# A change to a kernel

A Trainium2 kernel in raw Bass. Each change is traced through the code before it is run; then its result is given, and at the end why.

## The inputs

From the reference program:

~~~python
kernel_name = 'mk_metaformer_d2_conv_nhwc768_r4_4c4161'
~~~

The reference program's inputs, by name, type and shape:

~~~text
x: float32 [8, 16, 16, 192]
L0_conv_qkv_w: float32 [576, 192]
L0_conv_qkv_b: float32 [576]
L0_conv_proj_w: float32 [192, 192]
L0_conv_proj_b: float32 [192]
L0_conv_rel_pos_h: float32 [27, 16]
L0_conv_rel_pos_w: float32 [27, 16]
L0_ffn_in_weight: float32 [768, 192]
L0_ffn_in_bias: float32 [768]
L0_ffn_out_weight: float32 [768, 192]
L1_conv_w1: complex64 [4, 48, 48]
L1_conv_b1: complex64 [4, 48]
L1_conv_w2: complex64 [4, 48, 48]
L1_conv_b2: complex64 [4, 48]
L1_conv_Wb: float32 [192, 192]
L1_conv_bb: float32 [192]
L1_ffn_gate_w: float32 [8, 192]
L1_ffn_w1: float32 [8, 192, 768]
L1_ffn_b1: float32 [8, 768]
L1_ffn_w2: float32 [8, 768, 192]
L1_ffn_b2: float32 [8, 192]
~~~

## The kernel

This version passes the check below. Parts that the changes do not touch are left out, as marked.

~~~python
from contextlib import ExitStack
import concourse.bass as bass
from concourse import mybir
F32 = mybir.dt.float32
BF16 = mybir.dt.bfloat16
I32 = mybir.dt.int32
ALU = mybir.AluOpType
ACT = mybir.ActivationFunctionType
X = mybir.AxisListType.X
ds = bass.ds
P = 128
NIMG = 8
SIDE = 16
TOK = SIDE * SIDE
NTOK = NIMG * TOK
NT = NTOK // P
D = 192
C = 96
WS = 14
WIN = WS * WS
NH = 12
HD = 16
NPAIR = NH // 2
MAINC = WS * SIDE
EDGE = TOK - WIN
PAD0 = P
PAD1 = WIN - PAD0
KBLK = TOK + PAD1
KCOLS = PAD0 + NIMG * KBLK
HALF = 64
KROWS = HALF + 48
# ... lines 32 to 35 left out
HT = HID // P
FREQ = SIDE * (SIDE // 2 + 1)
FT = FREQ // 2
NE = 8
NTILE = 39
# ... lines 41 to 53 left out
MAX_BANKS = (0, 1, 7)
SCORE_BANKS = (2, 3, 4)
LINKS = 31
EARLY = 9
INVERT_AT = 2
TURN_AT = 6
REL_BANKS = ((0, 1, 7, 4), (5, 6, 2, 3), (4, 2, 3, 5), (6, 4, 2, 3))
# ... lines 61 to 65 left out
def metaformer(nc, a, out):
    with ExitStack() as ctx:
        def sb(name, shape, dt=F32, stack=ctx):
            return stack.enter_context(nc.sbuf_tensor(name, shape, dt))
        def sem(name):
            return ctx.enter_context(nc.semaphore(name))
        def dram(name, shape, dt=F32):
            return nc.dram_tensor(name, shape, dt, kind="Internal").ap()
        ps = ctx.enter_context(nc.psum_tensor("ps", [P, 8, 512], F32))
        q_d = [dram(f"q_d{k}", (D, NTOK), dt) for k, dt in enumerate((F32, BF16))]
        k_d = [dram(f"k_d{k}", (D, KCOLS), dt) for k, dt in enumerate((F32, BF16))]
        rel_d = [[dram(f"rel{r}_d{k}", (NH * WS, NTOK), dt) for r in "hw"] for k, dt in enumerate((F32, BF16))]
        o_d = dram("o_d", (D, NTOK))
        xs_d = dram("xs_d", (FREE + P, DX))
        x = sb("x", [P, NT, D])
        ident = sb("ident", [P, P])
        stat = sb("stat", [P, NT, 6])
        mv = sb("mv", [P, NT, 2])
        rstd = sb("rstd", [P, NT])
        spare = sb("spare", [1, 16])
        att = ExitStack()
        v_all = sb("v_all", [P, 2 * NIMG + NIMG + 1, D], stack=att)
        bv = sb("bv", [P, D], stack=att)
        vp = sb("vp", [P, 2, 2 * NIMG + NIMG + 1, 2, 32], stack=att)
        qa = sb("qa", [KROWS, 2, NTOK], stack=att)
        qb = sb("qb", [KROWS, 2, NTOK], BF16, stack=att)
        ka = sb("ka", [KROWS, 2, KCOLS], stack=att)
        kb = sb("kb", [KROWS, 2, KCOLS], BF16, stack=att)
        negm = sb("negm", [P, 2, 32], stack=att)
        nege = sb("nege", [P, 2, 8], stack=att)
        mrow = sb("mrow", [16, 2, WIN], stack=att)
        erow = sb("erow", [8, 2, P], stack=att)
# ... lines 98 to 107 stand in the diff
        rel4 = sb("rel4", [P, 2, WS, 4 * WS], stack=pre)
        rels = sb("rels", [8 * WS, 2, NTOK], stack=pre)
        xt1 = sb("xt1", [P, NIMG, 2, KBLK], stack=pre)
        wqkv = sb("wqkv", [P, WQKV], stack=pre)
        lowr = sb("lowr", [8 * WS, 2, NTOK], BF16, stack=pre)
        pre.close()
        pt = sb("pt", [98, 8, 2 * WIN], stack=att)
        pte = sb("pte", [P, 2, 2, NIMG * EDGE], stack=att)
        ot = sb("ot", [P, 2, 512], stack=att)
        ott = sb("ott", [P, 512], stack=att)
        onr = sb("onr", [P, 512], stack=att)
        rinv = sb("rinv", [P, 16], stack=att)
        att.close()
        def memory(offset, end):
            pos = [offset]
            def place(name, shape, dt=F32):
                t = nc.alloc_sbuf_tensor_at(name, shape, dt, offset=pos[0])
                size = 4
                for n in shape[1:]:
# ... lines 127 to 141 left out
        ao = up("ao", [C + 1, 2, NTOK])
# ... lines 143 to 148 left out
        idft = up("idft", [FT, 2, 2, TOK])
# ... lines 150 to 152 left out
        xnp = up("xnp", [P, 4, 4, HALF])
# ... lines 154 to 171 left out
        places = down("places", [P, NT])
# ... lines 173 to 189 left out
        add_wait = down("add_wait_i", [P, 40], I32)
        wrow = down("wrow", [P, 2])
        rows3 = down("rows3", [P, 4, DX])
        carry4 = down("carry4", [1, 1])
        xtm = down("xtm", [C, 2, 512])
        xst = down("xst", [P, 2, 2, P])
# ... lines 196 to 204 stand in the diff
                 "n_stat n_aggr n_var n_sd n_inv g_n g_t g_xt g_ps gchain g_exp g_both g_col g_rank g_run g_slot g_tab sc0 sc1 "
                 "tchain free_in res_out0 res_out1 "
                 "xs_in0 xs_in1 xs_in2 xs_in3 e_t e_xt e_wc e_h e_g e_y e_yb e_place e_wd e_w e_ys added0 added1")
        s = {n: sem(n) for n in names.split()}
        from_one = ("o_ok t_exp pv o_out res t4 f_ps "
                    "a_x a_y2 a_out e_ys").split()
        block = ctx.enter_context(nc.Block())
        def rel_done(eng, r):
            eng.wait_ge(s[("relh_ok", "relw_ok")[r % 2]], (8, 5, 16, 11)[r])
        def keys_stored(eng):
# ... lines 215 to 220 stand in the diff
        def rel_copies(eng, copy, r):
            kind = r % 2
            out_ = rels[:, kind, :].rearrange("p (b t) -> p b t", b=NIMG)
            for j in range(4):
                eng.wait_ge(s["rel_ps"], 4 * r + j + 1)
                bank = ps[0:8 * WS, REL_BANKS[r][j], :]
                if kind == 0:
                    rows = bank.rearrange("p (r x) -> p r x", r=4)
                    n = NIMG * WS
                    copy(out_[:, :, 4 * WS * j:4 * WS * (j + 1)].rearrange("p b (r w) -> p r b w", r=4),
                         rows[:, :, 0:n].rearrange("p r (b w) -> p r b w", b=NIMG), "relh_ok")
                    copy(out_[:, :, MAINC + 8 * j:MAINC + 8 * (j + 1)].rearrange("p b (r w) -> p r b w", r=4),
                         rows[:, :, n:P].rearrange("p r (b w) -> p r b w", b=NIMG), "relh_ok")
                else:
                    cols = bank.rearrange("p (r b h) -> p r b h", r=4, b=NIMG)
                    full = out_[:, :, 0:MAINC].rearrange("p b (h w) -> p w b h", w=WS)
                    if j < 3:
                        copy(full[:, 4 * j:4 * j + 4], cols, "relw_ok")
                    else:
                        copy(full[:, 12:14], cols[:, 0:2], "relw_ok")
                        copy(out_[:, :, MAINC:].rearrange("p b (h w) -> p w b h", w=2), cols[:, 2:4], "relw_ok")
        def last_rel_copies(eng, copy, r):
            kind = r % 2
            eng.wait_ge(s[f"rel_out{kind}"], 32)
            for j in range(4):
                jj, g = j // 2, j % 2
                out_ = rels[0:4 * WS, kind, g * NTOK // 2:(g + 1) * NTOK // 2].rearrange("p (b t) -> p b t", b=4)
                eng.wait_ge(s["rel_ps"], 4 * r + j + 1)
                bank = ps[0:4 * WS, REL_BANKS[r][j], :]
                if kind == 0:
                    rows = bank.rearrange("p (r x) -> p r x", r=8)
                    n = 4 * WS
                    copy(out_[:, :, 8 * WS * jj:8 * WS * (jj + 1)].rearrange("p b (r w) -> p r b w", r=8),
                         rows[:, :, 0:n].rearrange("p r (b w) -> p r b w", b=4), "relh_ok")
                    copy(out_[:, :, MAINC + 16 * jj:MAINC + 16 * (jj + 1)].rearrange("p b (r w) -> p r b w", r=8),
                         rows[:, :, n:HALF].rearrange("p r (b w) -> p r b w", b=4), "relh_ok")
                else:
                    cols = bank.rearrange("p (r b h) -> p r b h", r=8, b=4)
                    full = out_[:, :, 0:MAINC].rearrange("p b (h w) -> p w b h", w=WS)
                    if jj == 0:
                        copy(full[:, 0:8], cols, "relw_ok")
                    else:
                        copy(full[:, 8:14], cols[:, 0:6], "relw_ok")
                        copy(out_[:, :, MAINC:].rearrange("p b (h w) -> p w b h", w=2), cols[:, 6:8], "relw_ok")
        def key_cols(b):
            return PAD0 + b * KBLK
        def head(e):
            return slice(e * HALF, e * HALF + AUG)
        def gate_bank(group):
            return 6 if group == GROUPS - 1 else 0
        def rank_bank(group):
            return 7 if group == GROUPS - 1 else 5
        @block.sync
        def _(sp):
            for name in from_one:
                sp.sem_inc(s[name], 1)
# ... lines 277 to 291 stand in the diff
                sp.dma_start(k_d[low][P:D, 0:PAD0], pad[0:HALF, 1, :]).then_inc(s["kp_out"], 16)
            for i in range(NIMG):
                u = i % 2
                cols = slice(PAD0 + i * KBLK, PAD0 + (i + 1) * KBLK)
                sp.wait_ge(s["k1_low"], 2 * i + 2)
                for low, src in enumerate((kst, lowk)):
                    sp.dma_start(k_d[low][0:P, cols], src[:, u, 0, :]).then_inc(s[f"k1_out{u}"], 16)
                    sp.dma_start(k_d[low][P:D, cols], src[last_heads(i, True), u, 1, :]).then_inc(s[f"k1_out{u}"], 16)
            sp.dma_start(xs_d[FREE:, :], a["free_rows"]).then_inc(s["free_in"], 16)
            def store_rels(r):
                kind, rows = r % 2, (slice(0, 8 * WS), slice(8 * WS, 12 * WS))[r // 2]
                n = rows.stop - rows.start
                rel_done(sp, r)
                sp.dma_start(rel_d[0][kind][rows, :], rels[0:n, kind, :]).then_inc(s[f"rel_out{kind}"], 16)
                sp.wait_ge(s[f"low_ok{r}"], 1)
                sp.dma_start(rel_d[1][kind][rows, :], lowr[0:n, kind, :]).then_inc(s[f"rel_out{kind}"], 16)
            def load_pair(p, n, low, queries_keys=True, positions=True):
                Q, K = (qb, kb) if low else (qa, ka)
                for e in range(2):
                    r = e * HALF
                    sq = s[("lb" if low else "lf") + str(n)]
                    if queries_keys:
                        sp.dma_start(Q[r:r + HD, n, :], q_d[low][ds(HD * e + 2 * HD * p, HD), :]).then_inc(sq, 16)
                        sp.dma_start(K[r:r + HD, n, :], k_d[low][ds(HD * e + 2 * HD * p, HD), :]).then_inc(sq, 16)
                    if positions:
                        for kind in range(2):
                            sp.dma_start(Q[r + HD + WS * kind:r + HD + WS * (kind + 1), n, :],
                                         rel_d[low][kind][ds(WS * e + 2 * WS * p, WS), :]).then_inc(sq, 16)
            def max_rows(p, n):
                sp.wait_ge(s["m_row_ok"], 2 * p + 2)
                for e in range(2):
                    r = e * HALF + AUG - 1
                    row = qa[r:r + 1, n, :].rearrange("o (b t) -> o b t", b=NIMG)[:, :, 0:WIN]
                    sp.dma_start(row, mrow[8 * e:8 * e + 8, n, :]).then_inc(s["m_in"], 16)
                    row = qa[r:r + 1, n, :].rearrange("o (bp par t) -> o bp par t", bp=NIMG // 2, par=2)
                    sp.dma_start(row[:, :, :, WIN:],
# ... lines 328 to 336 stand in the diff
                    first = e * HALF + HD + WS * kind
                    sp.dma_start(qb[first:first + WS, 0, :], lowr[WS * e:WS * e + WS, kind, :]
                                 ).then_inc(s["lb0"], 16)
            store_rels(0)
# ... lines 341 to 348 stand in the diff
            load_pair(1, 1, 0)
            load_pair(2, 0, 1)
            for k in range(2):
                sp.wait_ge(s[f"rel_out{k}"], 64)
            def store_outputs(p, to_dram):
                sp.wait_ge(s["o_ok"], 1 + 2 * p + 2)
                for par in range(2):
                    for e in range(2):
                        r = HALF * par + 32 * e
                        src = ot[r:r + HD, :, :].rearrange("p k t -> p (k t)").rearrange("p (bp t) -> p bp t", bp=4)
                        if to_dram:
                            dst = o_d[HD * e + 2 * HD * p:HD * e + 2 * HD * p + HD, :]
                        else:
                            first = HD * e + 2 * HD * p - C
                            dst = ao[first:first + HD, 1, :]
                        dst = dst.rearrange("p (bp t) -> p bp t", bp=4)
                        sp.dma_start(dst[:, :, TOK * par:TOK * par + TOK], src).then_inc(s["o_out"], 16)
            for p in range(NPAIR - 1):
                n = p % 2
                if p > 0:
                    sp.wait_ge(s["t_ps"], 20 * p)
                    load_pair(p + 1, 1 - n, 0)
                    store_outputs(p - 1, True)
                max_rows(p + 1, 1 - n)
                if p + 3 < NPAIR:
                    sp.wait_ge(s["m_ps"], 20 * (p + 1) + 20)
                    load_pair(p + 3, 1 - n, 1)
# ... lines 376 to 379 left out
            for k in range(2):
                sp.wait_ge(s["o_ok"], 1 + 2 * (NPAIR - 1) + k + 1)
                for par in range(2):
                    for e in range(2):
                        r = HALF * par + 32 * e
                        rows = slice(C - 2 * HD + HD * e, C - HD + HD * e)
                        dst = ao[rows, 1, 4 * TOK * k:4 * TOK * (k + 1)].rearrange("p (q par t) -> p q par t", q=2, par=2)
                        sp.dma_start(dst[:, :, par, :], ot[r:r + HD, k, :].rearrange("p (q t) -> p q t", q=2)
# ... lines 388 to 391 left out
            for dst, name in ((gate, "gate"), (tri, "tri"), (rev, "rev"), (step128, "step128"),
                              (scan0, "scan0"), (first_slot, "first_slot"), (places, "places"), (add_base, "add_base")):
                sp.dma_start(dst[:], a[name]).then_inc(s["moe_in"], 16)
            sp.dma_start(ab2[:], a["ab2"].broadcast_to([FT, 4 * C])).then_inc(s["moe_in"], 16)
# ... lines 396 to 398 left out
            sp.dma_start(b2e[:].rearrange("p e d -> p (e d)"), a["b2e"].broadcast_to([P, NE * D])).then_inc(s["w3_in"], 16)
            for e in range(NE):
                sp.dma_start(xs_d[e * CAP:(e + 1) * CAP, :].rearrange("(t p) d -> p t d", p=P),
                             a["free_rows"].unsqueeze(1).broadcast_to([P, CAP // P, DX])).then_inc(s["free_in"], 16)
            sp.dma_start(out[NT], a["free_rows"][:, 0:D]).then_inc(s["res_out0"], 16)
            def store_residual(group):
                sp.wait_ge(s["res"], 1 + NT + 2 * group + 2)
# ... lines 406 to 409 left out
            def load_rows(j, b, first=None):
                if first is None:
                    first = first_slot_of(j)
                sp.dma_start(xs[:, b, :], xs_d[ds(first, P), :]).then_inc(s[f"xs_in{b}"], 16)
# ... lines 414 to 416 left out
            sp.wait_ge(s["sc0"], 16 * NT)
# ... lines 418 to 425 left out
            first = first_slot_of(EARLY)
            sp.wait_ge(s["sc1"], 16 * NT)
            sp.wait_ge(s["e_ys"], 1 + EARLY - XB + 1)
            load_rows(EARLY, EARLY % XB, first)
# ... lines 430 to 439 left out
                load_rows(j, j % XB)
        @block.gpsimd
        def _(pool):
            done = [0]
            def alone(ins):
                ins.then_inc(s["zero_ok"], 1)
# ... lines 446 to 477 stand in the diff
                        vp[0:rows, nbuf, lo:hi, :, 0:HD],
                        v_all[0:rows, lo:hi, ds(p * 32, 32)].rearrange("p k (e d) -> p k e d", e=2),
                        bv[0:rows, ds(p * 32, 32)].rearrange("p (e d) -> p e d", e=2).unsqueeze(1).broadcast_to(
                            [rows, hi - lo, 2, HD]), ALU.add
                    ).then_inc(s["v_pair"], 1)
                    pool.wait_ge(s["v_pair"], p * 2 + (1 if lo == 0 else 2))
            for r in (2, 3):
                rel_done(pool, r)
                pool.wait_ge(s["lb0"], 128)
# ... lines 487 to 489 left out
            pool.wait_ge(s["v1_ok"], 2 * NIMG)
            values(0, 0)
            values(1, 1)
            lates = [0]
            def late_op(ins):
                ins.then_inc(s["ones_ok"], 1)
# ... lines 496 to 502 stand in the diff
            late_op(nc.gpsimd.memset(xnp[:, :, :, BLK:], 1.0))
            nc.gpsimd.dma_start(wproj[0:C], a["wproj"][0:C]).then_inc(s["w2_in"], 16)
            nc.gpsimd.dma_start(wproj[C:C + 1], a["wproj"][C:C + 1]).then_inc(s["w2_in"], 16)
            for dst, name in ((wb, "wb"), (win, "win"), (wout, "wout"), (dft, "dft"), (idft, "idft"), (ab1, "ab1")):
                nc.gpsimd.dma_start(dst[:], a[name]).then_inc(s["w2_in"], 16)
# ... lines 508 to 510 left out
            late_op(nc.gpsimd.tensor_scalar(aw1[HALF:P, :, 0:BLK], aw1[HALF:P, :, 0:BLK], -1.0, None, ALU.mult))
            late_op(nc.gpsimd.tensor_scalar(aw2[HALF:CPLX, :, 0:BLK], aw2[HALF:CPLX, :, 0:BLK], -1.0, None, ALU.mult))
# ... lines 513 to 533 left out
            for j in range(NTILE):
# ... lines 535 to 540 left out
                if j >= 3:
                    first = pool.value_load(add_wait[0:1, j:j + 1], min_val=16, max_val=16 * NTILE)
                pool.wait_ge(s["e_ys"], 1 + j + 1)
                if j >= 3:
                    pool.wait_ge(s[f"added{1 - u}"], first)
# ... lines 546 to 558 left out
        def _(act):
            def copy(dst, src, done):
                nc.scalar.activation(dst, src, ACT.Copy).then_inc(s[done], 1)
# ... lines 562 to 568 left out
            def deviation(lo, hi):
                parts[0] += 1
                act.wait_ge(s["var_ok"], parts[0])
                nc.scalar.activation(rstd[:, lo:hi], rstd[:, lo:hi], ACT.Sqrt).then_inc(s["sd_ok"], 1)
            deviation(0, 4)
            def turned_image(i):
                act.wait_ge(s["t1"], i + 1)
                if i == NIMG - 1:
                    act.wait_ge(s["rel_ok"], 4)
                copy(xt1[:, i, :, 0:TOK], ps[:, i % 2, :].rearrange("p (c t) -> p c t", c=2), "xt1_ok")
            def queries(i):
                cols = slice(i * TOK, (i + 1) * TOK)
                rows = last_heads(i)
                act.wait_ge(s["q1_ps"], i + 1)
                nc.scalar.activation(qt[:, 0, cols], ps[:, 2 + 3 * (i % 2), 0:TOK], ACT.Identity, bias=bqk[:, 0:1]
                                     ).then_inc(s["q1_ok"], 1)
                act.wait_ge(s["b1_ps"], i + 1)
                nc.scalar.activation(qt[rows, 1, cols], ps[rows, 3 + 3 * (i % 2), 0:TOK], ACT.Identity,
                                     bias=bqk[rows, 1:2]).then_inc(s["q1_ok"], 1)
                act.wait_ge(s["q1_ok"], 2 * i + 2)
                copy(lowq[:, 0, cols], qt[:, 0, cols], "q1_low")
# ... lines 590 to 606 stand in the diff
            last_rel_copies(act, copy, 3)
            def exps(p, n, more):
                for tu in range(20):
                    if tu == 2 * TURN_AT and more:
                        turn_max(p + 1, 1 - n)
                    act.wait_ge(s["t_ps"], 20 * p + tu + 1)
                    if tu < 4:
                        dst, src = pte[:, tu % 2, tu // 2, :], ps[:, SCORE_BANKS[tu % 3], 0:NIMG * EDGE]
                    else:
                        dst, src = pt[:, (tu - 4) % 8, :], ps[0:98, SCORE_BANKS[tu % 3], 0:2 * WIN]
                    nc.scalar.activation(dst, src, ACT.Exp).then_inc(s["t_exp"], 1)
            def turn_max(p, n):
                act.wait_ge(s["m_turned"], p + 1)
                nc.scalar.activation(mrow[:, n, :], ps[0:16, MAX_BANKS[2], 0:WIN], ACT.Copy).then_inc(s["m_row_ok"], 1)
# ... lines 621 to 630 left out
            def turned_tokens(group):
                act.wait_ge(s["t4"], 1 + group + 1)
                for c in range(2):
                    copy(xt[:, c, :], ps[:, c, :], "xt4_ok")
            def turned_hidden(group):
                act.wait_ge(s["t4"], 1 + group + 1)
                for c in range(2):
                    copy(xh[:, c, :], ps[:, c, :], "xt4_ok")
# ... lines 639 to 727 left out
        def _(dve):
# ... lines 729 to 731 left out
            def normal(dst, t):
                return nc.vector.tensor_scalar(dst, x[:, ds(t, 1), :], mvf[:, ds(t * 2, 1)], rstd[:, ds(t, 1)],
                                               ALU.subtract, ALU.mult)
            parts, aggrs = [0], [0]
            def variances(n, lo, hi, eps):
                dve.wait_ge(s["stat_ok"], NT * (n - 1) + hi)
                for t in range(lo, hi):
                    nc.vector.bn_aggr(mv[:, t, :], stat[:, t, :]).then_inc(s["aggr_ok"], 1)
                aggrs[0] += hi - lo
                dve.wait_ge(s["aggr_ok"], aggrs[0])
                nc.vector.tensor_scalar(rstd[:, lo:hi], mv[:, lo:hi, 1], eps, None, ALU.add).then_inc(s["var_ok"], 1)
            def inv_std(lo, hi):
                parts[0] += 1
                dve.wait_ge(s["sd_ok"], parts[0])
                nc.vector.reciprocal(rstd[:, lo:hi], rstd[:, lo:hi]).then_inc(s["rstd_ok"], 1)
                dve.wait_ge(s["rstd_ok"], parts[0])
            nc.vector.memset(spare[:], 1.0).then_inc(s["spare_ok"], 1)
            def first_stats(j):
# ... lines 750 to 755 stand in the diff
            def normal_image(u, t):
                for k in range(2):
                    normal(xn1[:, u, k:k + 1, :], t + k).then_inc(s["n1"], 1)
            normal_image(0, 0)
# ... lines 760 to 765 stand in the diff
                nc.vector.tensor_copy(kpad[:, q, :], bias.broadcast_to([P, PAD0])).then_inc(s["pad_ok"], 1)
                nc.vector.tensor_copy(lowp[:, q, :], bias.broadcast_to([P, PAD0])).then_inc(s["pad_ok"], 1)
# ... lines 768 to 778 stand in the diff
                if i >= 2:
                    dve.wait_ge(s[f"k1_out{u}"], 64 * (i // 2))
                nc.vector.tensor_scalar(kst[:, u, 0, 0:TOK], ps[:, 4 + 3 * u, 0:TOK], bqk[:, 2:3], HD ** -0.5,
                                        ALU.add, ALU.mult).then_inc(s["k1_ok"], 1)
                dve.wait_ge(s["b1_ps"], i + 1)
                nc.vector.tensor_scalar(kst[rows, u, 1, 0:TOK], ps[rows, 3 + 3 * u, 0:TOK], bqk[rows, 3:4], HD ** -0.5,
                                        ALU.add, ALU.mult).then_inc(s["k1_ok"], 1)
                dve.wait_ge(s["k1_ok"], 2 * i + 2)
                nc.vector.tensor_copy(lowk[:, u, 0, 0:TOK], kst[:, u, 0, 0:TOK]).then_inc(s["k1_low"], 1)
                nc.vector.tensor_copy(lowk[rows, u, 1, 0:TOK], kst[rows, u, 1, 0:TOK]).then_inc(s["k1_low"], 1)
            for i in range(NIMG):
                if i + 2 < NIMG:
# ... lines 791 to 796 stand in the diff
            for r in range(2):
                rel_done(dve, r)
                copy(lowr[:, r, :], rels[:, r, :], f"low_ok{r}")
            def maxima(p, n, mu):
                dve.wait_ge(s["m_ps"], 20 * p + mu + 1)
                if mu < 16:
                    e, b = mu % 2, mu // 2
                    dst = negm[0:98, n, 8 * e + b:8 * e + b + 17:16]
                    src = ps[0:98, MAX_BANKS[mu % 3], 0:2 * WIN].rearrange("p (q k) -> p q k", q=2)
                else:
                    e, hb = mu % 2, (mu - 16) // 2
                    dst = nege[:, n, 4 * e + 2 * hb:4 * e + 2 * hb + 2]
                    src = ps[:, MAX_BANKS[mu % 3], :].rearrange("p (q k) -> p q k", q=2)
                nc.vector.tensor_reduce(dst, src, X, ALU.max, negate=True).then_inc(s["m_red"], 1)
            def by_block(t):
                return t.rearrange("p (b c) -> p b c", c=32)
            def sums_out(p, k, step):
# ... lines 814 to 817 left out
                elif step == 1:
                    dve.wait_ge(s["o_tr"], done + 1)
                    nc.vector.reciprocal(rinv[:], by_block(ott[:])[:, :, HD]).then_inc(s["o_rec"], 1)
                elif step == 2:
                    dve.wait_ge(s["o_rec"], done + 1)
                    nc.vector.tensor_tensor(by_block(onr[:])[:, :, 0:HD], by_block(ott[:])[:, :, 0:HD],
                                            rinv[:].unsqueeze(2).broadcast_to([P, 16, HD]), ALU.mult
# ... lines 825 to 830 left out
            def pair(p, n):
                first = p == 0
                for mu in range(MAX_AHEAD, 20):
                    step = mu - MAX_AHEAD - INVERT_AT
                    if 0 <= step < 4 and not first:
# ... lines 836 to 932 left out
            def token_rows(group):
# ... lines 934 to 936 left out
                for k in range(4):
                    nc.vector.tensor_scalar(rows[group][:, k:k + 1, 0:D], x[:, ds(group * 4 + k, 1), :], mv4[:, k, 0:1],
                                            rstd4[:, k:k + 1], ALU.subtract, ALU.mult).then_inc(s["g_n"], 1)
# ... lines 940 to 994 left out
            def table(lo, n):
# ... lines 996 to 1058 left out
            def result(j, b, u, adds, e=None):
# ... lines 1060 to 1067 left out
                nc.vector.scalar_tensor_tensor(wrow[:, 0:1], xs[:, b, D + 3:D + 4], tile["rev"][:, ds(j, 1)],
                                               xs[:, b, D + 2:D + 3], ALU.is_equal, ALU.mult).then_inc(s["e_wd"], 1)
# ... lines 1070 to 1072 left out
                nc.vector.tensor_scalar(ys[:, u, :], yb[:], wrow[:, 1:2], None, ALU.mult).then_inc(s["e_ys"], 1)
# ... lines 1074 to 1144 left out
        def _(pe):
# ... lines 1146 to 1150 left out
            def turn_image(i):
                pe.wait_ge(s["n1"], 2 * i + 2)
                if i >= 2:
                    pe.wait_ge(s["xt1_ok"], i - 1)
# ... lines 1155 to 1158 left out
                last.then_inc(s["t1"], 1)
            def halves(q):
                return slice(HALF * q, HALF * q + HALF)
            def project_image(i):
                pe.wait_ge(s["xt1_ok"], i + 1)
                if i >= 2:
                    pe.wait_ge(s["q1_ok"], 2 * (i - 1))
                    pe.wait_ge(s["k1_ok"], 2 * (i - 1))
# ... lines 1167 to 1173 left out
                mm(queries, wqkv[halves(0), HALF_QK:HALF_QK + P], xt_[halves(0), 0], start=False, stop=True
                   ).then_inc(s["q1_ps"], 1)
                mm(keys, wqkv[halves(1), HALF_QK:HALF_QK + P], xt_[halves(1), 1], start=False, stop=True
                   ).then_inc(s["k1_ps"], 1)
                mm(both, wqkv[halves(0), HALF_B + part:HALF_B + part + P], xt_[halves(0), 0], start=False, stop=True
                   ).then_inc(s["b1_ps"], 1)
            def image_values(i):
                if i >= 2:
                    pe.wait_ge(s["v1_ok"], 2 * (i - 1))
                banks = VALUE_BANKS[i % 2]
                out_ = [ps[0:98, banks[q], 0:D] for q in range(2)] + [ps[:, LAST_VALUE_BANK, 0:D]]
                cols = [slice(98 * q, 98 * q + 98) for q in range(2)] + [slice(WIN, KBLK)]
                for m, q in enumerate((0, 1, 0)):
                    if m == 2:
                        pe.wait_ge(s["v1_ok"], 2 * i)
                    mm(out_[m], xt1[:, i, 1 - q, cols[m]], wqkv[:, WV + q * D:WV + (q + 1) * D], start=True, stop=False)
                for m, q in enumerate((0, 1, 0)):
                    last = mm(out_[m], xt1[halves(q), i, q, cols[m]], wqkv[halves(q), WV + 2 * D:WV + 3 * D],
                              start=False, stop=True)
                last.then_inc(s["v1_ps"], 1)
# ... lines 1194 to 1201 left out
            pe.wait_ge(s["q1_ok"], 2 * (NIMG - 1))
            pe.wait_ge(s["k1_ok"], 2 * (NIMG - 1))
            image_values(0)
            def relative(r):
                kind = r % 2
                qi = qt[:, 0, :].rearrange("p (b t) -> p b t", b=NIMG)
                for j in range(4):
                    if (r, j) == (0, 3):
                        pe.wait_ge(s["v1_ok"], 2)
                    for q in range(4):
                        i = 4 * j + q
                        table = rel8[:, kind, i % WS, :]
                        dst = ps[0:8 * WS, REL_BANKS[r][j], q * P:(q + 1) * P]
                        if kind == 0:
# ... lines 1216 to 1225 stand in the diff
                for jj in range(2):
                    for q in range(8):
                        i = 8 * jj + q
                        for g in range(2):
                            table = rel4[halves(g), kind, i % WS, :]
                            qi = qt[halves(g), 1, g * NTOK // 2:(g + 1) * NTOK // 2].rearrange("p (b t) -> p b t", b=4)
                            dst = ps[0:4 * WS, REL_BANKS[r][2 * jj + g], q * HALF:(q + 1) * HALF]
                            if kind == 0:
                                mm(dst[:, 0:4 * WS], table, qi[:, :, WS * i:WS * i + WS], start=True, stop=True)
                                last = mm(dst[:, 4 * WS:HALF], table, qi[:, :, MAINC + 2 * i:MAINC + 2 * i + 2],
                                          start=True, stop=True)
                            elif i < WS:
                                last = mm(dst, table, qi[:, :, i:MAINC:WS], start=True, stop=True)
                            else:
                                last = mm(dst, table, qi[:, :, MAINC + i - WS:TOK:2], start=True, stop=True)
                            if q == 7:
                                last.then_inc(s["rel_ps"], 1)
            pe.wait_ge(s["rel_ok"], 4)
            pe.wait_ge(s["q1_ok"], 2 * NIMG)
            pe.wait_ge(s["k1_ok"], 2 * NIMG)
# ... lines 1246 to 1251 left out
            def max_unit(p, n, mu):
# ... lines 1253 to 1259 left out
                if mu < 16:
                    e, b = mu % 2, mu // 2
                    for q in range(2):
                        last = mm(ps[0:98, bank, q * WIN:(q + 1) * WIN],
                                  qb[head(e), n, b * TOK + 98 * q:b * TOK + 98 * q + 98],
                                  kb[head(e), n, key_cols(b):key_cols(b) + WIN], start=True, stop=True)
# ... lines 1266 to 1308 left out
            def product(p, n, w):
                pe.wait_ge(s["t_exp"], 1 + 20 * p + 4 * w + 4)
                if w == 0:
                    def edge(k, par):
                        return ps[:, 5 + k, :].rearrange("p (q t) -> p q t", q=2)[:, :, WIN:]
                    for k in range(2):
                        for par in range(2):
                            for e in range(2):
                                r = HALF * par + 32 * e
# ... lines 1318 to 1320 left out
                        for q in range(2):
                            for par in range(2):
                                for e in range(2):
                                    r = HALF * par + 32 * e
# ... lines 1325 to 1327 left out
                else:
                    for kt in range(2):
                        for par in range(2):
                            for e in range(2):
                                b = 2 * w - 2 + par
                                k, q = b // 4, b % 4 // 2
                                r = HALF * par + 32 * e
                                last = mm(ps[r:r + 32, 5 + k, q * TOK:q * TOK + WIN], vp[0:98, n, 2 * b + kt, e, :],
                                          pt[:, (2 * b + e) % 8, kt * WIN:(kt + 1) * WIN], start=(kt == 0), stop=(kt == 1))
                last.then_inc(s["pv"], 1)
            def pair(p, n):
                first = p == 0
                for j in range(10):
# ... lines 1341 to 1348 left out
                    if j == 0:
                        if not first:
# ... lines 1351 to 1353 left out
                    score_units(p, n, j)
                    for mu in mus[2:]:
                        max_unit(whose, buf, mu)
                    if j in PRODUCT_AT:
                        if PRODUCT_AT[j] == 0:
                            pe.wait_ge(s["o_tr"], 2 * p)
# ... lines 1360 to 1366 stand in the diff
                if mu in VALUES_AT:
                    image_values(VALUES_AT[mu])
                if mu in LAST_REL_AT:
                    r = LAST_REL_AT[mu]
                    if r == 2:
                        pe.wait_ge(s["v1_ok"], 12)
                    else:
                        rel_done(pe, 2)
                    last_relative(r)
            max_turn(0, 0)
            rel_done(pe, 3)
# ... lines 1378 to 1383 stand in the diff
                pair(p, p % 2)
            product(NPAIR - 1, 1, 4)
            def project(i, bank):
                for k in range(2):
                    last = two(ps[:, bank, k * D:(k + 1) * D], lambda c: ao[:, c, ds(i * TOK + k * P, P)],
                               lambda c: wproj[:, c, :])
# ... lines 1390 to 1409 left out
            def turn_hidden(src):
                for c in range(2):
                    for k in range(4):
                        last = nc.tensor.transpose(ps[:, c, k * P:(k + 1) * P], src[:, k, 64 * c:64 * c + P], ident[:])
                last.then_inc(s["t4"], 1)
            def hidden_layer(it):
# ... lines 1416 to 1428 left out
                pe.wait_ge(s["res"], 1 + NT // 2 + it * 2)
# ... lines 1430 to 1439 left out
            pe.wait_ge(s["res"], 1 + NT // 2)
# ... lines 1441 to 1472 left out
            def second_layer(it):
                pe.wait_ge(s["xt4_ok"], 2 * GROUPS + it * 2 + 2)
                pe.wait_ge(s["res"], 1 + NT + it * 2)
# ... lines 1476 to 1478 left out
                for k in range(4):
                    i, f = k // 2, k % 2
                    first = i * FREQ + f * FT
# ... lines 1482 to 1558 left out
            def first(j, u, gelus):
# ... lines 1560 to 1606 left out
def constants():
    import numpy as np
    order = window_order()
    h, w = order // SIDE, order % SIDE
    win = (w >= WS) * 1 + (h >= WS) * 2
    kconst = np.zeros((32, KCOLS), np.float32)
    def put(col, kh, kw, pens):
        kconst[kh, col] = 1
# ... lines 1615 to 1617 left out
        kconst[31, col] = 1
# ... lines 1619 to 1630 left out
    qconst = np.zeros((4, NIMG, TOK), np.float32)
    for i in range(3):
        qconst[i][:, win == i + 1] = BIG
    qconst = qconst.reshape(4, NTOK)
# ... lines 1635 to 1673 left out
def packed(w, b):
    import numpy as np
    cols = w.reshape(D, HT, P)
# ... lines 1677 to 1690 left out
def layout(v):
    import numpy as np
    order = window_order()
# ... lines 1694 to 1707 left out
    own = np.arange(P)[:, None] // HD
    own = np.concatenate([own == np.arange(8), own % 4 == np.arange(4)], 1).astype(np.float32)
    arr["rel"] = np.stack([np.concatenate([np.tile(np.concatenate(ts, 1), (8, 1)), own], 1) for ts in tabs], 1)
# ... lines 1711 to 1713 left out
    for n in range(4):
        first = HALF * (n % 2)
# ... lines 1716 to 1724 left out
    for n in range(4):
        for part in range(2):
            first = HALF * part
# ... lines 1728 to 1752 left out
~~~

## The check

Each version is built for the chip and then run in the instruction-level simulator with its race detector on. The run must end, and the outputs must be finite and agree with the reference within bounds. A version can fail by a data race, a semaphore race, a deadlock, NaN or inf, wrong values, a read of memory that it has not written, or a refusal by the build. The simulator fills memory that was never written with NaN and refuses most reads of bytes that still belong to an earlier tile. The race detector takes semaphore waits and drains, with what follows from them, as order. Queue order serves between TensorE's matmuls and transposes, except in the row-tile case below; on another engine it does not order a compute instruction's write after an earlier compute instruction's read, whatever the distance. It also counts as data races, when nothing orders them, two engines on one PSUM bank and 32-partition quadrant, reads included; two matmuls from different row tiles of one tiling mode into one bank and quadrant; and two Pool instructions in which different Q7 cores both read or both write the same 16 partitions, the cores being counted from each operand's start partition. A wait on an engine's compute instruction covers its earlier compute instructions. Most reads of SBUF or PSUM bytes last written under another tensor's name are refused, padding included.

## Change 1, to the kernel above

~~~diff
--- before.py
+++ after.py
@@ -98,10 +98,13 @@
         pre = ExitStack()
         qt = sb("qt", [P, 2, NTOK], stack=pre)
         lowq = sb("lowq", [P, 2, NTOK], BF16, stack=pre)
-        kst = sb("kst", [P, 2, 2, KBLK], stack=pre)
-        kpad = sb("kpad", [P, 2, PAD0], stack=pre)
-        lowk = sb("lowk", [P, 2, 2, KBLK], BF16, stack=pre)
-        lowp = sb("lowp", [P, 2, PAD0], BF16, stack=pre)
+        keep = ExitStack()
+        kst = sb("kst", [P, 2, 2, KBLK], stack=keep)
+        kpad = sb("kpad", [P, 2, PAD0], stack=keep)
+        lowk = sb("lowk", [P, 2, 2, KBLK], BF16, stack=keep)
+        lowp = sb("lowp", [P, 2, PAD0], BF16, stack=keep)
+        keep.close()
+        qw = sb("qw", [P, 6 * KBLK + 3 * PAD0], stack=pre)
         xn1 = sb("xn1", [P, 2, 2, D], stack=pre)
         bqk = sb("bqk", [P, 6], stack=pre)
         rel8 = sb("rel8", [P, 2, WS, 8 * WS], stack=pre)
@@ -196,9 +199,9 @@
         rows = [over_xh("rows0", [P, 4, DX])] + [ht_end(f"rows{k}", [P, 4, DX]) for k in (1, 2)] + [rows3]
         names = ("spare_ok x_in0 x_in1 x_in2 x_in3 ident_in b_in bv_in rel_in rel_ok w1_in wv_in w2_in w3_in "
                  "stat_ok aggr_ok var_ok sd_ok rstd_ok ones_ok zero_ok "
-                 "n1 t1 xt1_ok q1_ps k1_ps b1_ps v1_ps q1_ok k1_ok v1_ok k1_out0 k1_out1 q1_out kp_out "
-                 "rel_ps relh_ok relw_ok rel_out0 rel_out1 low_ok0 low_ok1 low_ok2 low_ok3 k1_low q1_low bks_ok pad_ok "
-                 "const_in lb0 lb1 lf0 lf1 v_pair "
+                 "n1 t1 xt1_ok q1_ps k1_ps b1_ps v1_ps q1_ok k1_ok v1_ok k1_out0 k1_out1 q1_out q_low_out kp_out "
+                 "rel_ps relh_ok relw_ok rel_out0 rel_out1 low_ok0 low_ok1 low_ok2 low_ok3 k1_low q1_low qw_ok bks_ok pad_ok "
+                 "const_in const_late lb0 lb1 lf0 lf1 v_pair "
                  "m_ps m_red m_turned m_row_ok m_in t_ps t_exp pv o_zero o_tr o_rec o_nrm o_ok o_out o_last0 o_last1 "
                  "ao_in p_ps res n4 t4 xt4_ok h_ps h_ok f_ps "
                  "a_x a_xf a_p1 a_y1 a_p2 a_y2 a_out moe_in xz "
@@ -215,6 +218,14 @@
             for k in range(2):
                 eng.wait_ge(s[f"k1_out{k}"], 64 * (NIMG // 2))
             eng.wait_ge(s["kp_out"], 64)
+        def spread(eng, kind):
+            for tables, n, first in ((rel8, 8, WIN), (rel4, 4, WIN + 8)):
+                shape = [P, WS, n, WS]
+                entries = xt1[:, NIMG - 1, kind, 0:WIN].rearrange("p (i k) -> p i k", i=WS)
+                own = xt1[:, NIMG - 1, kind, first:first + n]
+                eng.tensor_tensor(tables[:, kind].rearrange("p i (n k) -> p i n k", n=n),
+                                  entries.unsqueeze(2).broadcast_to(shape),
+                                  own.unsqueeze(1).unsqueeze(3).broadcast_to(shape), ALU.mult).then_inc(s["rel_ok"], 1)
         def last_heads(i, keys=False):
             first = HALF * ((i >= NIMG // 2) != keys)
             return slice(first, first + HALF)
@@ -277,15 +288,18 @@
             def tokens(j):
                 sp.dma_start(x[:, 4 * j:4 * j + 4, :], a["xp"].rearrange("t p d -> p t d")[:, 4 * j:4 * j + 4, :]
                              ).then_inc(s[f"x_in{j}"], 16)
+            sp.dma_start(xt1[:, NIMG - 1, :, 0:WIN + 12], a["rel"]).then_inc(s["rel_in"], 16)
             tokens(0)
             sp.dma_start(ident[:], a["ident"]).then_inc(s["ident_in"], 16)
             sp.dma_start(wqkv[:, 0:WV], a["wqkv"][:, 0:WV]).then_inc(s["w1_in"], 16)
             sp.dma_start(bqk[:, 0:4], a["bqk"]).then_inc(s["b_in"], 16)
-            sp.dma_start(xt1[:, NIMG - 1, :, 0:WIN + 12], a["rel"]).then_inc(s["rel_in"], 16)
             for j in range(1, 4):
                 tokens(j)
             sp.dma_start(wqkv[:, WV:], a["wqkv"][:, WV:]).then_inc(s["wv_in"], 16)
             sp.dma_start(bv[:], a["bv"].broadcast_to([P, D])).then_inc(s["bv_in"], 16)
+            for e in range(2):
+                sp.dma_start(qb[e * HALF + 44:e * HALF + 48, 0, :], a["qconst_low"].bitcast(BF16)).then_inc(s["const_in"], 16)
+                sp.dma_start(kb[e * HALF + 16:e * HALF + 48, 0, :], a["kconst_low"].bitcast(BF16)).then_inc(s["const_in"], 16)
             sp.wait_ge(s["pad_ok"], 8)
             for low, pad in enumerate((kpad, lowp)):
                 sp.dma_start(k_d[low][0:P, 0:PAD0], pad[:, 0, :]).then_inc(s["kp_out"], 16)
@@ -328,9 +342,8 @@
                                  erow[4 * e:4 * e + 4, n, :].rearrange("p (par t) -> p par t", par=2)[:, :, 4:]
                                  ).then_inc(s["m_in"], 16)
             keys_stored(sp)
-            sp.wait_ge(s["q1_out"], 16 * 2 * NIMG)
+            sp.wait_ge(s["q_low_out"], 16 * NIMG)
             load_pair(0, 0, 1, positions=False)
-            load_pair(0, 0, 0, positions=False)
             for kind in range(2):
                 sp.wait_ge(s[f"low_ok{kind}"], 1)
                 for e in range(2):
@@ -341,8 +354,9 @@
             store_rels(1)
             for k in range(2):
                 sp.wait_ge(s[f"rel_out{k}"], 32)
+            sp.wait_ge(s["q1_out"], 48)
+            load_pair(0, 0, 0)
             load_pair(1, 1, 1)
-            load_pair(0, 0, 0, queries_keys=False)
             max_rows(0, 0)
             store_rels(2)
             store_rels(3)
@@ -446,32 +460,29 @@
                 done[0] += 1
                 pool.wait_ge(s["zero_ok"], done[0])
             alone(nc.gpsimd.memset(xt1[:, :, :, TOK:], 0.0))
+            pool.wait_ge(s["rel_in"], 16)
+            spread(nc.gpsimd, 1)
+            pool.wait_ge(s["rstd_ok"], 2)
             alone(nc.gpsimd.memset(v_all[:, 3 * NIMG, :], 0.0))
             alone(nc.gpsimd.memset(vp[:, :, :, :, HD:], 1.0))
-            pool.wait_ge(s["rel_in"], 16)
-            for kind in range(2):
-                for tables, n, first in ((rel8, 8, WIN), (rel4, 4, WIN + 8)):
-                    shape = [P, WS, n, WS]
-                    entries = xt1[:, NIMG - 1, kind, 0:WIN].rearrange("p (i k) -> p i k", i=WS)
-                    own = xt1[:, NIMG - 1, kind, first:first + n]
-                    nc.gpsimd.tensor_tensor(tables[:, kind].rearrange("p i (n k) -> p i n k", n=n),
-                                            entries.unsqueeze(2).broadcast_to(shape),
-                                            own.unsqueeze(1).unsqueeze(3).broadcast_to(shape), ALU.mult
-                                            ).then_inc(s["rel_ok"], 1)
-            for n in range(2):
-                for e in range(2):
-                    nc.gpsimd.dma_start(qa[e * HALF + 44:e * HALF + 48, n, :], a["qconst"]).then_inc(s["const_in"], 16)
-                    nc.gpsimd.dma_start(ka[e * HALF + 16:e * HALF + 48, n, :], a["kconst"]).then_inc(s["const_in"], 16)
-                    nc.gpsimd.dma_start(qb[e * HALF + 44:e * HALF + 48, n, :], a["qconst_low"].bitcast(BF16)
-                                        ).then_inc(s["const_in"], 16)
-                    nc.gpsimd.dma_start(kb[e * HALF + 16:e * HALF + 48, n, :], a["kconst_low"].bitcast(BF16)
-                                        ).then_inc(s["const_in"], 16)
             for i in range(0, NIMG, 2):
                 cols = slice(i * TOK, (i + 2) * TOK)
                 pool.wait_ge(s["q1_low"], 2 * i + 4)
-                for low, src in enumerate((qt, lowq)):
-                    nc.gpsimd.dma_start(q_d[low][0:P, cols], src[:, 0, cols]).then_inc(s["q1_out"], 16)
-                    nc.gpsimd.dma_start(q_d[low][P:D, cols], src[last_heads(i), 1, cols]).then_inc(s["q1_out"], 16)
+                nc.gpsimd.dma_start(q_d[1][0:P, cols], lowq[:, 0, cols]).then_inc(s["q_low_out"], 16)
+                nc.gpsimd.dma_start(q_d[1][P:D, cols], lowq[last_heads(i), 1, cols]).then_inc(s["q_low_out"], 16)
+            nc.gpsimd.dma_start(q_d[0][0:P, :], qt[:, 0, :]).then_inc(s["q1_out"], 16)
+            for i in (0, NIMG // 2):
+                cols = slice(i * TOK, (i + NIMG // 2) * TOK)
+                nc.gpsimd.dma_start(q_d[0][P:D, cols], qt[last_heads(i), 1, cols]).then_inc(s["q1_out"], 16)
+            for n in range(2):
+                for e in range(2):
+                    nc.gpsimd.dma_start(qa[e * HALF + 44:e * HALF + 48, n, :], a["qconst"]).then_inc(s["const_late"], 16)
+                    nc.gpsimd.dma_start(ka[e * HALF + 16:e * HALF + 48, n, :], a["kconst"]).then_inc(s["const_late"], 16)
+                    if n == 0:
+                        nc.gpsimd.dma_start(qb[e * HALF + 44:e * HALF + 48, 1, :], a["qconst_low"].bitcast(BF16)
+                                            ).then_inc(s["const_late"], 16)
+                        nc.gpsimd.dma_start(kb[e * HALF + 16:e * HALF + 48, 1, :], a["kconst_low"].bitcast(BF16)
+                                            ).then_inc(s["const_late"], 16)
             def values(p, nbuf):
                 for lo, hi, rows in ((0, 2 * NIMG, 98), (2 * NIMG, 3 * NIMG + 1, P)):
                     nc.gpsimd.tensor_tensor(
@@ -496,7 +507,8 @@
                 lates[0] += 1
                 pool.wait_ge(s["ones_ok"], lates[0])
             keys_stored(pool)
-            pool.wait_ge(s["q1_out"], 16 * 2 * NIMG)
+            pool.wait_ge(s["q_low_out"], 16 * NIMG)
+            pool.wait_ge(s["q1_out"], 48)
             for k in range(2):
                 pool.wait_ge(s[f"rel_out{k}"], 64)
             late_op(nc.gpsimd.memset(ao[C:C + 1, :, :], 1.0))
@@ -590,17 +602,25 @@
                 copy(lowq[rows, 1, cols], qt[rows, 1, cols], "q1_low")
             act.wait_ge(s["b_in"], 16)
             turned_image(0)
-            deviation(4, NT)
+            deviation(4, 8)
             for i in range(NIMG):
                 if i + 1 < NIMG:
                     turned_image(i + 1)
                 queries(i)
+                if i == 0:
+                    deviation(8, NT)
             def image_values(i):
                 a_, b_ = VALUE_BANKS[i % 2]
                 act.wait_ge(s["v1_ps"], i + 1)
                 copy(v_all[:, 2 * NIMG + i, :], ps[:, LAST_VALUE_BANK, 0:D], "v1_ok")
                 copy(v_all[0:98, 2 * i:2 * i + 2, :], ps[0:98, a_:b_ + 1, 0:D], "v1_ok")
             image_values(0)
+            keys_stored(act)
+            by_rows = qt[:, 0, :].rearrange("p (b t) -> p b t", b=NIMG)
+            by_cols = qw[:, 0:NTOK].rearrange("p (b w h) -> p b w h", b=NIMG, w=SIDE)
+            for b in range(NIMG):
+                copy(by_cols[:, b, 0:WS, :], by_rows[:, b, 0:MAINC].rearrange("p (h w) -> p w h", w=WS), "qw_ok")
+            copy(by_cols[:, :, WS:, :], by_rows[:, :, MAINC:].rearrange("p b (h w) -> p b w h", w=2), "qw_ok")
             rel_copies(act, copy, 1)
             for i in range(1, 6):
                 image_values(i)
@@ -750,6 +770,8 @@
                 dve.wait_ge(s[f"x_in{j}"], 16)
                 for t in range(4 * j, 4 * j + 4):
                     stats(t)
+            dve.wait_ge(s["rel_in"], 16)
+            spread(nc.vector, 0)
             first_stats(0)
             variances(1, 0, 4, 1e-6)
             inv_std(0, 4)
@@ -760,6 +782,8 @@
             dve.wait_ge(s["b_in"], 16)
             nc.vector.tensor_scalar(bqk[:, 4:6], bqk[:, 2:4], HD ** -0.5, None, ALU.mult).then_inc(s["bks_ok"], 1)
             normal_image(1, 2)
+            first_stats(1)
+            variances(1, 4, 8, 1e-6)
             dve.wait_ge(s["bks_ok"], 1)
             for q in range(2):
                 bias = bqk[:, 4 + q:5 + q]
@@ -768,11 +792,8 @@
                 for dst in (kst, lowk):
                     nc.vector.tensor_copy(dst[:, :, q, TOK:], bias.unsqueeze(2).broadcast_to([P, 2, PAD1])
                                           ).then_inc(s["pad_ok"], 1)
+            inv_std(4, 8)
             dve.wait_ge(s["pad_ok"], 8)
-            for j in range(1, 4):
-                first_stats(j)
-            variances(1, 4, NT, 1e-6)
-            inv_std(4, NT)
             def keys(i, u):
                 rows = last_heads(i, True)
                 dve.wait_ge(s["k1_ps"], i + 1)
@@ -791,6 +812,11 @@
                     dve.wait_ge(s["t1"], i + 1)
                     normal_image(i % 2, 2 * i + 4)
                 keys(i, i % 2)
+                if i == 0:
+                    for j in range(2, 4):
+                        first_stats(j)
+                    variances(1, 8, NT, 1e-6)
+                    inv_std(8, NT)
             def copy(dst, src, done):
                 nc.vector.tensor_copy(dst, src).then_inc(s[done], 1)
             rel_copies(dve, copy, 0)
@@ -1216,10 +1242,11 @@
                             mm(dst[:, 0:NIMG * WS], table, qi[:, :, WS * i:WS * i + WS], start=True, stop=True)
                             last = mm(dst[:, NIMG * WS:P], table, qi[:, :, MAINC + 2 * i:MAINC + 2 * i + 2],
                                       start=True, stop=True)
-                        elif i < WS:
-                            last = mm(dst, table, qi[:, :, i:MAINC:WS], start=True, stop=True)
                         else:
-                            last = mm(dst, table, qi[:, :, MAINC + i - WS:TOK:2], start=True, stop=True)
+                            if i == 0:
+                                pe.wait_ge(s["qw_ok"], NIMG + 1)
+                            last = mm(dst, table, qw[:, 0:NTOK].rearrange("p (b w h) -> p b w h", b=NIMG, w=SIDE)[:, :, i, :],
+                                      start=True, stop=True)
                     last.then_inc(s["rel_ps"], 1)
             def last_relative(r):
                 kind = r % 2
@@ -1360,7 +1387,7 @@
                             pe.wait_ge(s["v_pair"], 2 * p + 2)
                         product(p, n, PRODUCT_AT[j])
             rel_done(pe, 0)
-            pe.wait_ge(s["const_in"], 16 * 16)
+            pe.wait_ge(s["const_in"], 64)
             pe.wait_ge(s["lb0"], 128)
             for mu in range(20):
                 max_unit(0, 0, mu)
@@ -1378,6 +1405,7 @@
             for i in (6, 7):
                 image_values(i)
             pe.wait_ge(s["lb1"], 128)
+            pe.wait_ge(s["const_late"], 192)
             for mu in range(MAX_AHEAD):
                 max_unit(1, 1, mu)
             for p in range(NPAIR):
~~~

### Trace

1. Hunks in order.
   - Allocation: kst, kpad, lowk, lowp go on stack `keep`, which is closed; `qw` [P, 6*KBLK+3*PAD0] then takes that space.
   - Names: adds q_low_out, qw_ok, const_late.
   - `spread(eng, kind)`: writes rel8 and rel4 from xt1, increments rel_ok.
   - SP start: the rel load goes first; four const loads of qb/kb, n=0, increment const_in.
   - SP queries: waits on q_low_out, and later on q1_out 48; the two loads of pair 0 in fp32 merge.
   - Pool: spread(1), a wait on rstd_ok 2, split query stores, late const loads on const_late.
   - Pool late wait: q_low_out and q1_out.
   - ACT: three deviations; keys_stored, then nine copies into qw.
   - DVE: spread(0), statistics in three parts.
   - PE: relative(1) reads qw after qw_ok; waits const_in 64 and const_late 192.

2. qw space. KBLK = 256+68 = 324. Old bytes: kst 2*2*324*4 = 5184, kpad 1024, lowk 2592, lowp 512, total 9312. qw is (1944+384)*4 = 9312, so nothing after it moves. Does an ACT write to qw meet a pending read of kst or lowk? `keys_stored(act)` waits k1_out0 and k1_out1 at 256 each: four DMAs of 16 for each of four images per buffer. It also waits kp_out 64, which is four DMAs. SP issued those after k1_low and pad_ok, so the DVE accesses precede too. Closed.

3. Is all of qw that PE reads written under that name? Eight copies fill w 0..13 of each image, and the ninth fills w 14..15 of all, so columns 0..2047 are covered. qw_ok reaches 9 and PE waits `NIMG + 1`. For i=0 PE formerly took `qi[:, :, i:MAINC:WS]`, 16 h per image; `[:, :, i, :]` gives the same (b, h) order. For i=14 it formerly took MAINC+0 in steps of 2, which the ninth copy places at w=14. Values agree. ACT reads its own qt after the q1_ok waits in `queries`.

4. Does that wait make a cycle? PE in relative(1) needs ACT past image_values(0), and v1_ps 1 comes from image_values(0) before relative. ACT needs k1_out, hence k1_low from DVE keys and SP stores, all from projections already issued. No cycle.

5. spread. rel_ok: Pool gives 2 and DVE gives 2; ACT and PE wait for 4, the full sum. The DVE operands lie wholly in SBUF, start at partition 0, and have the three free dims that the same instruction had on Pool. The kinds are disjoint in rel8, rel4 and xt1. ACT's overwrite of image 7 is held by `act.wait_ge(s["rel_ok"], 4)`.

6. Statistics. DVE: variances on 0-4, 4-8, 8-16 give var_ok 1, 2, 3; ACT deviations wait 1, 2, 3; inv_std waits sd_ok 1, 2, 3. First trip: inv_std(4,8) needs ACT past turned_image(0), which needs t1 1 from n1 2, already given. Trip i=0 normalises tiles 4, 5 after inv_std(4,8). inv_std(8,NT) needs ACT past queries(0), fed by projection 0 and n1 4. Trip i=2 uses tile 8, ready by then; trip 5 uses 14, 15. Pool's wait for rstd_ok 2 is met by inv_std(4,8). Its zero_ok increments now come later; the readers of zero_ok are left out.

7. Query stores. q_low_out: four trips of two DMAs, 128 = 16*NIMG. q1_out: one DMA plus two, 48. The last trip waits q1_low 16, so all of qt is written before its stores. SP's low load follows q_low_out 128, and load_pair(0, 0, 0) follows q1_out 48. lf0 still totals 128: eight DMAs either way. lb0 also stays at 128.

8. Constants for the first max units. const_in: qb and kb for two e, 4*16 = 64; PE waits 64 before max_unit(0,0,*), which reads qb and kb at n=0. const_late: qa and ka give 8 DMAs, qb and kb at n=1 give 4, so 192. PE waits 192 before max_unit(1,1,*) and before any pair reads qa. The PE reads are ordered.

9. Are other writers of those rows ordered? Pool's late load writes `qa[e * HALF + 44:e * HALF + 48, n, :]`: rows 44..47 and 108..111, every column, n=0 included. `max_rows` writes `r = e * HALF + AUG - 1` of qa. AUG is on a line left out, but the layout fixes it. HD 16 plus 2*14 position rows reach 44, four constant rows reach 48, and KROWS = HALF + 48. kconst's row 31 of ones, at row 47 of K, multiplies the max row. So AUG = 48 and max_rows(0, 0) writes rows 47 and 111 of qa, n=0. Both DMAs write the same bytes.

10. What orders the two? SP waits `s["m_row_ok"], 2 * p + 2` = 2. The printed chain is ACT turn_max(0,0) on m_turned 1, from PE max_turn(0, 0), which follows max_unit(0,0,0..19). Before those PE waits rel_done(0), const_in 64 and lb0 128, and during the loop v1_ok and rel_done(2). `pe.wait_ge(s["const_late"], 192)` stands after max_turn(0, 0), rel_done(pe, 3), image_values(6), (7) and lb1. Formerly the wait for const_in 256 came before the max units and covered the qa loads, so this order did exist and has been lost.

11. Does another edge supply it? SP also waits q1_out 48. Pool issues the const loads after those stores, so their completion says nothing of later DMAs. Pool's later instructions (low_ok2, v_pair) show only that the loads were issued. The DMA page of the Trainium skill says DMAs are not ordered by sharing engines or queues, and that the order available is the completion semaphore. The one printed waiter on const_late is PE, too late. score_units(0,0) cannot help, since it consumes the max row.

12. Could the second m_row_ok increment follow const_late? Its line is left out. max_rows(0, 0) needs both increments, and the printed one follows m_turned 1; an edge through const_late would have to come from pair 1's maxima, and no printed line suggests it. For n=1, max_rows(1, 1) needs pair 1's max units, which follow const_late 192, so only n=0 is exposed.

13. Weighing. The overlay, counts, statistics and spread close. The break is two unordered DMA writes to qa rows 47 and 111, n=0: Pool's qconst load against SP's max_rows(0, 0). If the late load landed second, zeros would replace the maxima. The detector should report the missing order whatever the timing, so a data race is the forecast.

Verdict before the run: it fails with a data race (chance of passing: 8 in 100).

### Result

The version failed with a data race.

~~~text
RaceCondition: Single-core race (core 0)
WRITE(qa) without proper synchronization with prior op WRITE(qa) that updates const_late to 16, but this WRITE only waited on const_late >= 0. Both are SDMA packets (numbered per (queue, engine) ring, over the whole run, in the order their producers registered them): prior is packets on SWDGE queue 0 (qPoolDynamic) engines 0,1,2,3 (#11 on engine 0); current is packets on HWDGE queue of SP (qSPDynamicHW) engines 0,1,2,3,4,5,6,7 (#79 on engine 0): different DMA queues, and nothing but a waited semaphore orders packets across queues. Remedy: wait the earlier DMA's semaphore before issuing the lat [cut]
Prior Instruction I-812 :  PL DMACopy out=[dt.float32@qa_set+180224:[[4096, 4], [1, 2048]]] in=[dt.float32@in_qconst_set:[[2048, 4], [1, 2048]]] queue=qPoolDynamic mode=Copy oob_is_err=True cce_op=AluOpType.bypass single_packet=False ant_dge_precooked=False  update:S[const_late]+=16
Current Instruction I-261 :  SP DMACopy wait:S[m_row_ok]>=2 out=[dt.float32@qa_set+192512:[[4096, 1], [256, 8], [1, 196]]] in=[dt.float32@mrow_set:[[392, 8], [1, 1], [1, 196]]] queue=qSPDynamicHW mode=Copy oob_is_err=True cce_op=AluOpType.bypass single_packet=False ant_dge_precooked=False  update:S[m_in]+=16
~~~

## Trying a fix

Steps 9 to 11 found this fault. At 4096 elements a row, offset 180224 is row 44, four rows long, and 192512 is row 47. I-261 waited m_row_ok 2 but const_late 0. SP must wait the full const_late 192 before max_rows(0, 0); the remedy text is cut.

~~~diff
--- before.py
+++ after.py
@@ -358,4 +358,5 @@
             load_pair(0, 0, 0)
             load_pair(1, 1, 1)
+            sp.wait_ge(s["const_late"], 192)
             max_rows(0, 0)
             store_rels(2)
~~~

The twelve late loads total 192, so SP issues both kinds of max row, for both heads, only after every constant has landed; later max_rows calls follow on the same queue. Pool issues these loads after q1_low waits and for them needs nothing that SP issues behind the new wait, so no cycle appears. The remaining risk is a second fault in the overlay or on left-out lines, such as readers of zero_ok. Chance of passing: 88 in 100.

The patched version passed the check.

The run confirms that the wait for `const_late` 192 removes the reported race and that no deadlock follows; the patched version was not run on a chip. The patch cures the fault. The count takes in all twelve late loads, though only the `qa` loads at n = 0 meet these rows. All that SP issues after it, the two remaining rel stores included, also stands behind it. PE's wait, moved before `max_turn(0, 0)`, may be another place; that rests on left-out lines of the `m_turned` and `m_row_ok` chain and was not run.

## Why change 1 failed

The deciding rule, in the message and on the Trainium skill's DMA page, is that DMAs on different queues are not ordered by the order in which they are issued; a waited completion semaphore orders them. Before the change PE's `16 * 16` wait ahead of the maxima covered these loads. A chip is exposed too: a late load would put qconst's fourth row, zeros in the printed lines, over the maxima (not run).

The trace in hindsight. The forecast was right. Steps 9 to 11 decided it. The message's "const_late >= 0" settles the doubt in step 12, which rested on a left-out `m_row_ok` line. Row 111 is likely the same fault, for the message names only row 47; the patched version's wait covers both.

Step 6 is false in "Its zero_ok increments now come later": there are three printed `alone` memsets, and that of `xt1[:, :, :, TOK:]` keeps its place. Only two moved behind `pool.wait_ge(s["rstd_ok"], 2)`. The same step's "the readers of zero_ok are left out" can hold only for other engines, since Pool's own wait on `zero_ok` in `alone` is printed.

To carry over. When DMA loads move to a new semaphore with a later wait, check each later writer of the same bytes as well as the readers: the old wait may have ordered a second DMA into a row of the loaded block.
